# A change to a kernel

A Trainium2 kernel in Tile for eight cores. Each change is traced through the code before it is run; then its result is given, and at the end why.

## The reference

~~~python
import numpy as np
import jax
import jax.numpy as jnp
def _softmax(x, axis=-1):
    return jax.nn.softmax(x, axis=axis)
def _gelu(x):
    return jax.nn.gelu(x, approximate=True)
def _silu(x):
    return jax.nn.silu(x)
def _sigmoid(x):
    return jax.nn.sigmoid(x)
def _layernorm(x, axis=-1, eps=1e-05):
    m = jnp.mean(x, axis=axis, keepdims=True)
    v = jnp.var(x, axis=axis, keepdims=True)
    return (x - m) / jnp.sqrt(v + eps)
def _scatter_add(tgt, idx, src, axis=0):
    return tgt.at[idx].add(src)
def _segment_sum(src, seg, n):
    return jax.ops.segment_sum(src, seg, n)
kernel_name = 'mk_adaln_d1_jaxref_r8_cdbb3a'
def setup_float32(seed: int=0):
    np.random.seed(seed)
    _w = jnp.asarray
    def _L0_attn_setup():
        import jax, jax.numpy as jnp
        import numpy as np
        B, S, HID, QK, H = (2, 256, 256, 256, 16)
        DK, DV = (QK // H, HID // H)
        EPS = 1e-05
        key = jax.random.key(0)
        ks = jax.random.split(key, 8)
        sd = 1.0 / np.sqrt(HID)
        inp = {'x': jax.random.normal(ks[0], (B, S, HID), jnp.float32), 'wq': jax.random.normal(ks[1], (HID, QK), jnp.float32) * sd, 'bq': jnp.zeros((QK,), jnp.float32), 'wk': jax.random.normal(ks[2], (HID, QK), jnp.float32) * sd, 'bk': jnp.zeros((QK,), jnp.float32), 'wv': jax.random.normal(ks[3], (HID, HID), jnp.float32) * sd, 'bv': jnp.zeros((HID,), jnp.float32), 'wg': jax.random.normal(ks[4], (HID, HID), jnp.float32) * sd, 'bg': jnp.zeros((HID,), jnp.float32), 'wo': jax.random.normal(ks[5], (HID, HID), jnp.float32) * sd, 'bo': jnp.zeros((HID,), jnp.float32), 'gn_w': jnp.ones((HID,), jnp.float32), 'gn_b': jnp.zeros((HID,), jnp.float32), 'gamma': 1.0 - jnp.exp(jnp.linspace(-np.log(32.0), -np.log(512.0), H)).astype(jnp.float32)}
        return inp
    _L0_attn_in = _L0_attn_setup()
    def _L0_ffn_setup():
        import jax, jax.numpy as jnp
        import numpy as np
        NUM_EXPERTS = 8
        TOP_K = 2
        EMB = 256
        MLP = 512
        B, S = (4, 128)
        key = jax.random.key(0)
        ks = jax.random.split(key, 5)
        scale_x = 1.0
        return {'x': jax.random.normal(ks[0], (B, S, EMB), dtype=jnp.float32), 'gate_kernel': jax.random.normal(ks[1], (EMB, NUM_EXPERTS), dtype=jnp.float32) / np.sqrt(EMB), 'w0_kernel': jax.random.normal(ks[2], (NUM_EXPERTS, EMB, MLP), dtype=jnp.float32) / np.sqrt(EMB), 'w1_kernel': jax.random.normal(ks[3], (NUM_EXPERTS, EMB, MLP), dtype=jnp.float32) / np.sqrt(EMB), 'wo_kernel': jax.random.normal(ks[4], (NUM_EXPERTS, MLP, EMB), dtype=jnp.float32) / np.sqrt(MLP)}
    _L0_ffn_in = _L0_ffn_setup()
    _L0_c = _w((lambda *s: np.random.randn(*s).astype(np.float32) * 0.05)(4, 256))
    _L0_wmod = _w((lambda *s: np.random.randn(*s).astype(np.float32) * 0.05)(256, 6 * 256) * 256 ** (-0.5))
    _d = {'L0_attn_x': _L0_attn_in['x'], 'L0_attn_wq': _L0_attn_in['wq'], 'L0_attn_bq': _L0_attn_in['bq'], 'L0_attn_wk': _L0_attn_in['wk'], 'L0_attn_bk': _L0_attn_in['bk'], 'L0_attn_wv': _L0_attn_in['wv'], 'L0_attn_bv': _L0_attn_in['bv'], 'L0_attn_wg': _L0_attn_in['wg'], 'L0_attn_bg': _L0_attn_in['bg'], 'L0_attn_wo': _L0_attn_in['wo'], 'L0_attn_bo': _L0_attn_in['bo'], 'L0_attn_gn_w': _L0_attn_in['gn_w'], 'L0_attn_gn_b': _L0_attn_in['gn_b'], 'L0_attn_gamma': _L0_attn_in['gamma'], 'L0_ffn_gate_kernel': _L0_ffn_in['gate_kernel'], 'L0_ffn_w0_kernel': _L0_ffn_in['w0_kernel'], 'L0_ffn_w1_kernel': _L0_ffn_in['w1_kernel'], 'L0_ffn_wo_kernel': _L0_ffn_in['wo_kernel'], 'L0_c': _L0_c, 'L0_wmod': _L0_wmod}
    _x0 = _d['L0_attn_x']
    _d['L0_attn_x'] = jax.random.normal(jax.random.fold_in(jax.random.key(0), 1), (4, 512, 256), dtype=_x0.dtype)
    del _x0
    return _d
def reference_float32(L0_attn_x, L0_attn_wq, L0_attn_bq, L0_attn_wk, L0_attn_bk, L0_attn_wv, L0_attn_bv, L0_attn_wg, L0_attn_bg, L0_attn_wo, L0_attn_bo, L0_attn_gn_w, L0_attn_gn_b, L0_attn_gamma, L0_ffn_gate_kernel, L0_ffn_w0_kernel, L0_ffn_w1_kernel, L0_ffn_wo_kernel, L0_c, L0_wmod):
    def _L0_attn_ref(x, wq, bq, wk, bk, wv, bv, wg, bg, wo, bo, gn_w, gn_b, gamma):
        import jax, jax.numpy as jnp
        import numpy as np
        B, S, HID, QK, H = (2, 256, 256, 256, 16)
        DK, DV = (QK // H, HID // H)
        EPS = 1e-05
        b, s, hid = x.shape
        h = gamma.shape[0]
        dk = wq.shape[1] // h
        dv = hid // h
        q = (x @ wq + bq).reshape(b, s, h, dk).transpose(0, 2, 1, 3)
        k = (x @ wk + bk).reshape(b, s, h, dk).transpose(0, 2, 1, 3)
        v = (x @ wv + bv).reshape(b, s, h, dv).transpose(0, 2, 1, 3)
        idx = jnp.arange(s)
        diff = idx[:, None] - idx[None, :]
        expn = jnp.maximum(diff, 0).astype(x.dtype)
        dmask = jnp.where(diff >= 0, gamma[:, None, None] ** expn, 0.0)
        scores = jnp.einsum('bhnd,bhmd->bhnm', q, k) * dmask
        ret = jnp.einsum('bhnm,bhmv->bhnv', scores, v)
        mean = ret.mean(axis=(2, 3), keepdims=True)
        var = ((ret - mean) ** 2).mean(axis=(2, 3), keepdims=True)
        norm = (ret - mean) * jax.lax.rsqrt(var + EPS)
        norm = norm * gn_w.reshape(h, dv)[None, :, None, :] + gn_b.reshape(h, dv)[None, :, None, :]
        ro = norm.transpose(0, 2, 1, 3).reshape(b, s, hid)
        gate = jax.nn.silu(x @ wg + bg)
        out = gate * ro @ wo + bo
        return out
    def _L0_ffn_ref(x, gate_kernel, w0_kernel, w1_kernel, wo_kernel):
        import jax, jax.numpy as jnp
        import numpy as np
        NUM_EXPERTS = 8
        TOP_K = 2
        EMB = 256
        MLP = 512
        B, S = (4, 128)
        gate_logits = jnp.einsum('bsd,de->bse', x, gate_kernel)
        top_k_weights, top_k_indices = jax.lax.top_k(gate_logits, TOP_K)
        top_k_weights = jax.nn.softmax(top_k_weights.astype(jnp.float32), axis=-1).astype(x.dtype)
        one_hot = jax.nn.one_hot(top_k_indices, NUM_EXPERTS, dtype=x.dtype)
        combine = jnp.einsum('bsk,bske->bse', top_k_weights, one_hot)
        h0 = jnp.einsum('bsd,edm->bsem', x, w0_kernel)
        h1 = jnp.einsum('bsd,edm->bsem', x, w1_kernel)
        inter = jax.nn.silu(h0) * h1
        out = jnp.einsum('bse,bsem,emd->bsd', combine, inter, wo_kernel)
        return out
    x = L0_attn_x
    mod = (_silu(L0_c) @ L0_wmod).reshape(L0_c.shape[0], 6, 1, -1)
    sa, ca, ga, sb, cb, gb = (mod[:, 0], mod[:, 1], mod[:, 2], mod[:, 3], mod[:, 4], mod[:, 5])
    ga = (2 * (ga >= 0) - 1) * jnp.maximum(jnp.abs(ga), 0.25)
    gb = (2 * (gb >= 0) - 1) * jnp.maximum(jnp.abs(gb), 0.25)
    h = _layernorm(x, axis=-1) * (1 + ca) + sa
    x = x + ga * _L0_attn_ref(h, L0_attn_wq, L0_attn_bq, L0_attn_wk, L0_attn_bk, L0_attn_wv, L0_attn_bv, L0_attn_wg, L0_attn_bg, L0_attn_wo, L0_attn_bo, L0_attn_gn_w, L0_attn_gn_b, L0_attn_gamma)
    h = _layernorm(x, axis=-1) * (1 + cb) + sb
    x = x + gb * _L0_ffn_ref(h, L0_ffn_gate_kernel, L0_ffn_w0_kernel, L0_ffn_w1_kernel, L0_ffn_wo_kernel)
    return x
_drawn_inputs = setup_float32
def setup_float32(seed=0):
    import zlib
    import numpy as np
    out = dict(_drawn_inputs(seed))
    spreads = {'L0_attn_bq': (0.0, 0.45),
     'L0_attn_bk': (0.0, 0.39),
     'L0_attn_bv': (0.0, 0.381),
     'L0_attn_bg': (0.0, 0.438),
     'L0_attn_bo': (0.0, 0.286),
     'L0_attn_gn_w': (1.0, 0.2),
     'L0_attn_gn_b': (0.0, 0.416)}
    factors = {}
    for name, (base, spread) in spreads.items():
        noise = np.random.default_rng([zlib.crc32(name.encode()), seed]).standard_normal(out[name].shape)
        drawn = base * np.exp(spread * noise) if base else spread * noise
        out[name] = jnp.asarray(drawn.astype(out[name].dtype))
    for name, factor in factors.items():
        out[name] = (out[name] * factor).astype(out[name].dtype)
    return out
def setup_inputs():
    return {k: jnp.asarray(v).astype(jnp.bfloat16) for k, v in setup_float32(0).items()}
def reference(**inputs):
    out = reference_float32(**{k: v.astype(jnp.float32) for k, v in inputs.items()})
    return jax.tree.map(lambda v: v.astype(jnp.bfloat16), out)
~~~

## The kernel

This version passes the check below.

~~~python
import concourse.bass as bass
import concourse.tile as tile
from concourse import mybir
from concourse.libnrt import (
    PhysicalAddress,
    get_dma_mask_from_physical,
    logical_to_physical_core_id,
)
F32 = mybir.dt.float32
BF = mybir.dt.bfloat16
I32 = mybir.dt.int32
U32 = mybir.dt.uint32
ALU = mybir.AluOpType
ACT = mybir.ActivationFunctionType
ENG = mybir.EngineType
EPS = 1e-5
C = 96
def input_shard_spec():
    b = ("core_a", "core_b")
    spec = {"L0_attn_x": (b, None, None), "L0_c": (b, None)}
    for n in ("wq", "wk", "wv", "wg"):
        spec["L0_attn_" + n] = (None, "hbm")
    for n in ("bq", "bk", "bv", "bg", "gn_w", "gn_b", "gamma"):
        spec["L0_attn_" + n] = ("hbm",)
    return spec
def kernel(tc, ins, outs):
    nc = tc.nc
    A = {k.replace("L0_", "").replace("attn_", "").replace("ffn_", "f_"): v[:] for k, v in ins.items()}
    out = outs[0][:]
    pid = nc.partition_id()
    hh = pid % 2
    with (
        tc.sbuf_pool(name="cst", bufs=1) as cst,
        tc.sbuf_pool(name="wts", bufs=1) as wts,
        tc.sbuf_pool(name="act", bufs=1) as act,
        tc.sbuf_pool(name="rot", bufs=2) as rot,
    ):
        def wview(n):
            return A[n].rearrange("(k p) n -> p k n", p=128)
        GGr = act.tile([128, 2, 256], BF, name="GGr")
        abr = act.tile([128, 2], F32, name="abr")
        F = act.tile([128, 8, 512], BF, name="F")
        Fz = F[:].rearrange("p r n -> p (r n)").bitcast(U32)
        nc.vector.memset(Fz[:, 0:1024], 0)
        nc.gpsimd.memset(Fz[:, 1024:2048], 0)
        with tc.collective(replica_groups=[list(range(8))], shared_outs=[GGr[:], abr[:], F[:]], sems=4) as cc:
            with (
                tc.psum_pool(name="ps1", bufs=1) as ps1,
                tc.psum_pool(name="pp", bufs=3) as pp,
                tc.manual_schedule(),
            ):
                ps2cm = tc.psum_pool(name="ps2", bufs=1)
                ps2 = ps2cm.__enter__()
                growb = cst.tile([128, 8], BF, name="growb")
                cT = cst.tile([128, 2], BF, name="cT")
                nc.scalar.dma_start(cT[:], A["c"].rearrange("o (k p) -> p (o k)", p=128), allow_slow_non_contiguous=True)
                wmod = wts.tile([128, 2, 1536], BF, name="wmod")
                wmv = A["wmod"].rearrange("(k p) n -> p k n", p=128)
                nc.scalar.dma_start(wmod[:, :, 0:512], wmv[:, :, 0:512])
                xb = act.tile([128, 4, 256], BF, name="xb")
                xv = A["x"][0].rearrange("(t p) d -> p t d", p=128)
                for h in range(2):
                    nc.sync.dma_start(xb[:, 2 * h:2 * h + 2, :], xv[:, 2 * h:2 * h + 2, :])
                nc.sync.dma_start(growb[:], A["gamma"].partition_broadcast(128))
                wqT = wts.tile([128, 2, 128], BF, name="wqT")
                wkv = wts.tile([128, 2, 256], BF, name="wkv")
                wgT = wts.tile([128, 2, 128], BF, name="wgT")
                nc.sync.dma_start(wkv[:, :, 0:128], wview("wk"))
                nc.sync.dma_start(wqT[:], wview("wq"))
                nc.sync.dma_start(wkv[:, :, 128:256], wview("wv"))
                zr = cst.tile([128, 128], F32, name="zr")
                brow = cst.tile([128, 256], BF, name="brow")
                ones = cst.tile([128, 128], BF, name="ones")
                nc.vector.memset(ones[:], 1.0)
                nc.vector.memset(brow[:].bitcast(U32), 0)
                nc.sync.dma_start(brow[0:1, 0:128], A["bk"].rearrange("(o n) -> o n", o=1))
                nc.sync.dma_start(brow[0:1, 128:256], A["bv"].rearrange("(o n) -> o n", o=1))
                nc.sync.dma_start(wgT[:], wview("wg"))
                nc.sync.dma_start(wmod[:, :, 512:1536], wmv[:, :, 512:1536])
                wo = wts.tile([128, 2, 256], BF, name="wo")
                nc.sync.dma_start(wo[:, 0, :], A["wo"][bass.ds(hh * 128, 128), :])
                nc.sync.dma_start(wo[:, 1, :], A["wo"][bass.ds(128 - hh * 128, 128), :])
                xo = act.tile([128, 2, 256], BF, name="xo")
                nc.sync.dma_start(xo[:], A["x"][0, bass.ds(hh * 256, 256), :].rearrange("(t p) d -> p t d", p=128))
                w0 = wts.tile([128, 8, 2, 512], BF, name="w0")
                w1 = wts.tile([128, 8, 2, 512], BF, name="w1")
                w2 = wts.tile([128, 8, 4, 256], BF, name="w2")
                bob = cst.tile([128, 256], BF, name="bob")
                nc.vector.memset(bob[:].bitcast(U32), 0)
                gk = wts.tile([128, 2, 8], BF, name="gk")
                nc.sync.dma_start(bob[0:1, :], A["bo"].rearrange("(o n) -> o n", o=1))
                nc.sync.dma_start(gk[:], A["f_gate_kernel"].rearrange("(k p) n -> p k n", p=128))
                def wload(e):
                    nc.sync.dma_start(w0[:, e], A["f_w0_kernel"][e].rearrange("(k p) n -> p k n", p=128))
                    nc.sync.dma_start(w1[:, e], A["f_w1_kernel"][e].rearrange("(k p) n -> p k n", p=128))
                    nc.sync.dma_start(w2[:, e], A["f_wo_kernel"][e].rearrange("(k p) n -> p k n", p=128))
                for e in range(4):
                    wload(e)
                ident = cst.tile([128, 128], BF, name="ident")
                nc.vector.memset(ident[:], 1.0)
                cols = cst.tile([128, 6], BF, name="cols")
                colf = cst.tile([128, 6], F32, name="colf")
                gsrc = A["gamma"]
                def colload(i, n):
                    nc.gpsimd.dma_start(cols[:, i:i + 1], A[n].rearrange("(p o) -> p o", o=1), allow_slow_non_contiguous=True)
                colload(0, "bq")
                colload(1, "bk")
                nc.gpsimd.dma_start(cols[:, 2:3], bass.AP(gsrc.tensor, gsrc.offset, [[1, 8], [0, 16], [1, 1]]),
                                    allow_slow_non_contiguous=True)
                nc.gpsimd.affine_select(out=ident[:], in_=ident[:], pattern=[[1, 128]], compare_op=ALU.is_equal,
                                        fill=0.0, base=0, channel_multiplier=-1)
                ipar = cst.tile([128, 2], I32, name="ipar")
                nc.gpsimd.iota(ipar[:], pattern=[[0, 2]], base=0, channel_multiplier=1)
                mhalf = cst.tile([128, 2], F32, name="mhalf")
                nc.vector.memset(mhalf[:], -0.5)
                epsr = cst.tile([128, 1], F32, name="epsr")
                nc.vector.memset(epsr[:], 0.0)
                vb = act.tile([128, 4, 8 * 128 + 128], BF, name="vb")
                GG = act.tile([128, 2, 2, 256], BF, name="GG")
                ob = act.tile([128, 512], BF, name="ob")
                x1 = act.tile([128, 2, 256], F32, name="x1")
                D = cst.tile([128, 8, 128], BF, name="D")
                sc = cst.tile([128, 2], BF, name="sc")
                nc.scalar.activation(sc[:], cT[:], ACT.Silu)
                vbz = vb[:, 2:4, :].rearrange("p c n -> p (c n)").bitcast(F32)
                nc.scalar.activation(vbz, epsr[:, 0:1].to_broadcast([128, 1152]), ACT.Copy)
                def dscan(hs):
                    for h in range(hs.start, hs.stop):
                        nc.vector.tensor_tensor_scan(D[:, h, :], growb[:, h:h + 1].to_broadcast([128, 128]), ident[:], 0.0, ALU.mult, ALU.add)
                st = act.tile([128, 4, 6], F32, name="st")
                mv = act.tile([128, 4, 2], F32, name="mv")
                rs = act.tile([128, 4], F32, name="rs")
                xn = act.tile([128, 4, 256], BF, name="xn")
                def lnstat(t):
                    nc.vector.bn_stats(st[:, t, :], xb[:, t, :])
                    nc.vector.bn_aggr(mv[:, t, :], st[:, t, :])
                    if t % 2:
                        ts = slice(t - 1, t + 1)
                        nc.vector.tensor_scalar(rs[:, ts], mv[:, ts, 1], EPS, None, ALU.add)
                        nc.gpsimd.tensor_tensor(rs[:, ts], rs[:, ts], mhalf[:], ALU.pow)
                lnstat(0)
                lnstat(1)
                nc.gpsimd.memset(vb[:, 0:2, :].rearrange("p c n -> p (c n)").bitcast(U32), 0)
                nc.gpsimd.memset(zr[:], 0.0)
                nc.vector.tensor_scalar(ipar[:], ipar[:], 4, 1, ALU.logical_shift_right, ALU.bitwise_and)
                nc.vector.bn_stats(st[:, 2, :], xb[:, 2, :])
                nc.vector.bn_aggr(mv[:, 2, :], st[:, 2, :])
                mpar = cst.tile([128, 2], F32, name="mpar")
                bd = cst.tile([128, 128], BF, name="bd")
                bda = cst.tile([128, 128], F32, name="bda")
                tri = cst.tile([128, 128], BF, name="tri")
                itc = cst.tile([128, C], BF, name="itc")
                it8 = cst.tile([128, 8], U32, name="it8")
                scb = cst.tile([128, 2, 128], BF, name="scb")
                modc = cst.tile([128, 8], F32, name="modc")
                def sel(t, v):
                    nc.gpsimd.memset(t[:], v)
                    tv = t[:].rearrange("p (a b) -> p a b", b=16)
                    nc.gpsimd.affine_select(out=tv, in_=tv, pattern=[[-16, 8], [0, 16]], compare_op=ALU.is_ge,
                                            fill=0.0, base=0, channel_multiplier=1)
                    nc.gpsimd.affine_select(out=tv, in_=tv, pattern=[[16, 8], [0, 16]], compare_op=ALU.is_ge,
                                            fill=0.0, base=15, channel_multiplier=-1)
                def vdiag(c):
                    return vb[:, c, 0:8 * 144].rearrange("p (h x) -> p h x", x=144)[:, :, 0:16]
                dk8 = D[:, :, 127]
                Dq = cst.tile([128, 128], F32, name="Dq")
                g128 = Dq[:, 127:128]
                bqe = cst.tile([128, 2], F32, name="bqe")
                hT = act.tile([128, 2, 512], BF, name="hT")
                qeo = act.tile([128, 2, 512], BF, name="qeo")
                qd = act.tile([128, 512], BF, name="qd")
                kT = act.tile([128, 512], BF, name="kT")
                kd = act.tile([128, 3, 128], BF, name="kd")
                sb_ = act.tile([128, 3, 128], BF, name="sb_")
                st2 = act.tile([128, 4, 6], F32, name="st2")
                gab = act.tile([128, 512], F32, name="gab")
                gsg = act.tile([128, 512], F32, name="gsg")
                wos = wts.tile([128, 2, 256], BF, name="wos")
                bog = act.tile([128, 256], BF, name="bog")
                pr = ps1.tile([128, 512], F32, name="pr")
                am = [rot.tile([128, 8, 128], BF, name="am%d" % c, tag="am") for c in range(4)]
                s3 = [rot.tile([128, 512], BF, name="s3%d" % c, tag="s3") for c in range(3)]
                hs_ = [slice(0, 256), slice(256, 512)]
                def warm(n):
                    for i in range(n):
                        nc.tensor.matmul(pr[:, 0:256].rearrange("p (a n) -> p a n", a=2), ones[:],
                                         ones[:].unsqueeze(1).to_broadcast([128, 2, 128]), start=True, stop=True)
                def modcols(j0, offs):
                    pm = pp.tile([128, 4], F32, name="pm%d" % j0, tag="pp")
                    for j, off in enumerate(offs):
                        for k in range(2):
                            nc.tensor.matmul(pm[:, j:j + 1], wmod[:, k, off:off + 128], sc[:, k:k + 1],
                                             start=(k == 0), stop=(k == 1))
                    return pm
                def modcols_evac(j0, pm):
                    nc.vector.tensor_copy(modc[:, j0:j0 + 2], pm[:, 0:2])
                    nc.vector.tensor_scalar_add(modc[:, j0 + 2:j0 + 4], pm[:, 2:4], 1.0)
                def norm(h):
                    for u in (2 * h, 2 * h + 1):
                        nc.vector.tensor_scalar(xn[:, u, :], xb[:, u, :], mv[:, u, 0:1], rs[:, u:u + 1], ALU.subtract, ALU.mult)
                def transp(h):
                    pt = pp.tile([128, 2, 256], BF, name="pt%d" % h, tag="pp")
                    for k in range(2):
                        for t in range(2):
                            nc.tensor.transpose(pt[:, k, t * 128:(t + 1) * 128], xn[:, 2 * h + t, k * 128:(k + 1) * 128], ident[:])
                    for k in range(2):
                        nc.scalar.activation(hT[:, k, hs_[h]], pt[:, k, :], ACT.Identity, bias=modc[:, k:k + 1], scale=modc[:, 2 + k:3 + k])
                def projk(h):
                    pk = pp.tile([128, 256], F32, name="pk%d" % h, tag="pp")
                    for k in range(2):
                        nc.tensor.matmul(pk[:], wkv[:, k, 0:128], hT[:, k, hs_[h]], start=(k == 0), stop=(k == 1))
                    nc.vector.tensor_scalar(kT[:, hs_[h]], pk[:], colf[:, 1:2], None, ALU.add)
                def projq(h):
                    pq = pp.tile([128, 256], F32, name="pq%d" % h, tag="pp")
                    for k in range(2):
                        nc.tensor.matmul(pq[:], wqT[:, k, :], hT[:, k, hs_[h]], start=(k == 0), stop=(k == 1))
                    for par in range(2):
                        nc.scalar.activation(qeo[:, par, hs_[h]], pq[:], ACT.Identity, bias=bqe[:, par:par + 1], scale=mpar[:, par:par + 1])
                    return pq
                def qdec(h, pq):
                    n0 = 1 - h
                    nc.vector.scalar_tensor_tensor(qd[:, h * 256 + n0 * 128:h * 256 + 256].rearrange("p (c n) -> p c n", n=128),
                                                   pq[:, n0 * 128:256].rearrange("p (c n) -> p c n", n=128),
                                                   colf[:, 0:1], Dq[:].unsqueeze(1).to_broadcast([128, 2 - n0, 128]), ALU.add, ALU.mult)
                def projkv(c):
                    pkv = pp.tile([128, 256], F32, name="pkv%d" % c, tag="pp")
                    o = 0 if c < 3 else 128
                    for k in range(2):
                        nc.tensor.matmul(pkv[:, o:256], hT[:, k, c * 128:(c + 1) * 128], wkv[:, k, o:256], start=(k == 0), stop=False)
                    nc.tensor.matmul(pkv[:, o:256], ones[:], brow[:, o:256], start=False, stop=True)
                    nc.scalar.activation(vdiag(c), pkv[:, 128:256].rearrange("p (h x) -> p h x", x=16), ACT.Copy)
                    if c < 3:
                        nc.vector.tensor_tensor(kd[:, c, :].rearrange("p (h x) -> p h x", x=16), pkv[:, 0:128].rearrange("p (h x) -> p h x", x=16),
                                                dk8.unsqueeze(2).to_broadcast([128, 8, 16]), ALU.mult)
                def projg(h):
                    pg = pp.tile([128, 256], F32, name="pg%d" % h, tag="pp")
                    for k in range(2):
                        nc.tensor.matmul(pg[:], wgT[:, k, :], hT[:, k, hs_[h]], start=(k == 0), stop=(k == 1))
                    nc.scalar.activation(GG[:, h, 1, :], pg[:], ACT.Silu, bias=colf[:, 3:4])
                def state(c):
                    pu = pp.tile([128, 128], F32, name="pu%d" % c, tag="pp")
                    nc.tensor.matmul(pu[:], kd[:, c, :], vdiag(c), start=True, stop=True)
                    if c == 0:
                        nc.vector.tensor_tensor(sb_[:, 0, :], pu[:], bd[:], ALU.mult)
                    else:
                        um = rot.tile([128, 128], F32, name="um")
                        nc.vector.tensor_tensor(um[:], pu[:], bd[:], ALU.mult)
                        nc.vector.scalar_tensor_tensor(sb_[:, c, :], sb_[:, c - 1, :], g128, um[:], ALU.mult, ALU.add)
                def scores(c):
                    cs = slice(c * 128, (c + 1) * 128)
                    pA = ps2.tile([128, 2, 512], F32, name="psA%d" % c, tag="sA")
                    pB = ps2.tile([128, 2, 512], F32, name="psB%d" % c, tag="sB")
                    for i in range(4):
                        r = slice(32 * i, 32 * i + 32)
                        nc.tensor.matmul((pA, pB)[i // 2][:, i % 2, 0:256].rearrange("p (a n) -> p a n", a=2), kT[r, cs], qeo[r, :, cs], start=True, stop=True,
                                         tile_position=(32 * i, 0))
                    return pA, pB
                def maskA(c, pA):
                    nc.vector.tensor_tensor(am[c][:, 0:4, :].rearrange("p (i a) n -> p i (a n)", a=2), pA[:, :, 0:256],
                                            D[:, 0:4, :].rearrange("p (i a) n -> p i (a n)", a=2), ALU.mult)
                def maskB(c, pB):
                    if c == 3:
                        nc.vector.tensor_tensor(am[c][:, 4:8, :].rearrange("p (i a) n -> p i (a n)", a=2), pB[:, :, 0:256],
                                                D[:, 4:8, :].rearrange("p (i a) n -> p i (a n)", a=2), ALU.mult)
                    else:
                        nc.scalar.activation(s3[c][:].rearrange("p (i m) -> p i m", i=2), pB[:, :, 0:256], ACT.Copy)
                        nc.gpsimd.tensor_tensor(am[c][:, 4:8, :].rearrange("p a n -> p (a n)"), s3[c][:], D[:, 4:8, :].rearrange("p a n -> p (a n)"), ALU.mult)
                def score(c):
                    pA, pB = scores(c)
                    maskA(c, pA)
                    maskB(c, pB)
                def retn(c):
                    cs = slice(c * 128, (c + 1) * 128)
                    if c:
                        nc.tensor.matmul(pr[:, cs], sb_[:, c - 1, :], qd[:, cs], start=True, stop=False)
                    for h in range(8):
                        nc.tensor.matmul(pr[:, cs], vb[:, c, h * 128:(h + 1) * 128], am[c][:, h, :], start=(c == 0 and h == 0), stop=(h == 7))
                    nc.vector.bn_stats(st2[:, c, :], pr[:, cs])
                def sqmean(a, b):
                    s3v = st2[:, a:b, :].rearrange("p c (h s) -> p (c h) s", s=3)
                    nc.vector.scalar_tensor_tensor(s3v[:, :, 0], s3v[:, :, 1], 64.0, s3v[:, :, 1], ALU.mult, ALU.mult)
                    if a == 0:
                        nc.vector.tensor_scalar(st2[:, 0, 0:1], st2[:, 0, 0:1], 512.0 * EPS, None, ALU.add)
                def gprod(a, b):
                    h = a // 2
                    g = slice(a % 2 * 128, a % 2 * 128 + (b - a) * 128)
                    nc.vector.tensor_tensor(GG[:, h, 0, g], pr[:, a * 128:b * 128], GG[:, h, 1, g], ALU.mult)
                def modrow(g):
                    gs = slice(g * 256, g * 256 + 256)
                    off = (512, 1280)[g]
                    pgm = pp.tile([128, 256], F32, name="pgm%d" % g, tag="pp")
                    for k in range(2):
                        nc.tensor.matmul(pgm[:], scb[:, k, :], wmod[:, k, off:off + 256], start=(k == 0), stop=(k == 1))
                    nc.scalar.activation(gab[:, gs], pgm[:], ACT.Abs, scale=2.0)
                    return pgm
                def modrow_evac(g, pgm, part=None):
                    gs = slice(g * 256, g * 256 + 256)
                    if part != 1:
                        nc.vector.tensor_scalar(gsg[:, gs], pgm[:], 0.0, 0.5, ALU.is_ge, ALU.subtract)
                    if part != 0:
                        nc.vector.scalar_tensor_tensor(gab[:, gs], gab[:, gs], 0.5, gsg[:, gs], ALU.max, ALU.mult)
                warm(12)
                modcols_evac(0, modcols(0, (0, 128, 256, 384)))
                warm(4)
                norm(0)
                nc.vector.tensor_copy(mpar[:, 1:2], ipar[:, 0:1])
                nc.vector.tensor_copy(colf[:, 0:3], cols[:, 0:3])
                lnstat(3)
                nc.vector.tensor_scalar(mpar[:, 0:1], mpar[:, 1:2], -1.0, 1.0, ALU.mult, ALU.add)
                nc.vector.tensor_scalar(bqe[:], mpar[:], colf[:, 0:1], None, ALU.mult)
                colload(3, "bg")
                colload(4, "gn_w")
                colload(5, "gn_b")
                transp(0)
                dscan(slice(0, 4))
                norm(1)
                warm(5)
                projk(0)
                pq0 = projq(0)
                nc.vector.tensor_tensor_scan(Dq[:], colf[:, 2:3].to_broadcast([128, 128]), zr[:], 1.0, ALU.mult, ALU.add)
                transp(1)
                qdec(0, pq0)
                dscan(slice(4, 8))
                score(0)
                warm(2)
                nc.vector.tensor_copy(scb[:], sc[:].unsqueeze(2).to_broadcast([128, 2, 128]))
                projk(1)
                pq1 = projq(1)
                projkv(0)
                warm(3)
                nc.vector.tensor_copy(colf[:, 3:6], cols[:, 3:6])
                sel(bd, 1.0)
                qdec(1, pq1)
                score(1)
                projkv(1)
                nc.scalar.activation(bda[:], bd[:], ACT.Copy, scale=1.0 / 8192.0)
                state(0)
                retn(0)
                pgm0 = modrow(0)
                projkv(2)
                score(2)
                projkv(3)
                state(1)
                retn(1)
                state(2)
                pA3, pB3 = scores(3)
                projg(0)
                nc.gpsimd.iota(it8[:], pattern=[[1, 8]], base=0, channel_multiplier=0, allow_small_or_imprecise_dtypes=True)
                nc.gpsimd.iota(itc[:], pattern=[[1, C]], base=1, channel_multiplier=0, allow_small_or_imprecise_dtypes=True)
                nc.gpsimd.memset(tri[:], 1.0)
                nc.gpsimd.affine_select(out=tri[:], in_=tri[:], pattern=[[1, 128]], compare_op=ALU.is_ge,
                                        fill=0.0, base=0, channel_multiplier=-1)
                nc.gpsimd.memset(bog[:].bitcast(U32), 0)
                maskA(3, pA3)
                retn(2)
                projg(1)
                maskB(3, pB3)
                gprod(0, 2)
                pm4 = modcols(4, (768, 896, 1024, 1152))
                pgm1 = modrow(1)
                ps2cm.__exit__(None, None, None)
                ps3cm = tc.psum_pool(name="ps3", bufs=1)
                ps3 = ps3cm.__enter__()
                pas = [ps3.tile([128, 256], F32, name="pa%d" % t)[:] for t in range(2)]
                pxt = [ps3.tile([128, 256], F32, name="pxt%d" % k)[:] for k in range(2)]
                kbs = [slice(0, 128), slice(128, 256)]
                sqmean(0, 3)
                modrow_evac(0, pgm0, 0)
                retn(3)
                sqmean(3, 4)
                gprod(2, 4)
                modcols_evac(4, pm4)
                pst = pp.tile([128, 24], F32, name="pst", tag="pp")
                nc.tensor.matmul(pst[:], bda[:], st2[:].rearrange("p c s -> p (c s)"), start=True, stop=True)
                for t in range(2):
                    nc.tensor.matmul(pas[t], ident[:], xo[:, t, :], start=True, stop=False)
                for k in range(2):
                    for t in range(2):
                        nc.tensor.matmul(pxt[k][:, kbs[t]], xo[:, t, kbs[k]], ident[:], start=(t == 0), stop=False)
                warm(4)
                ab = act.tile([128, 4], F32, name="ab")
                gm = act.tile([128, 3], F32, name="gm")
                def pair(dst, src, sem):
                    for arm in tc.SwitchCoreId([ENG.Pool]):
                        peer = arm.logical ^ 1
                        pp_ = logical_to_physical_core_id(peer, arm.node_id_4)
                        pa = PhysicalAddress.from_phys(pp_, node_id=arm.node_id_4)
                        mask = get_dma_mask_from_physical(arm.pa.phys, pp_)
                        cc.remote_dma(dst, src(peer % 2), remote_sem=sem, pid=pa.pnc, routing_id=pa.rid, dma_engine_mask=mask)
                        if sem is cc.sems[3]:
                            for sm, d in ((cc.sems[0], GGr), (sem, abr)):
                                cc.wait_inc(sm, bin(mask).count("1"), acquire=[d[:]])
                pair(GGr[:], lambda q: GG[:, q, :, :], cc.sems[0])
                nc.vector.tensor_reduce(gm[:], pst[:].rearrange("p (c s) -> p s c", s=3), mybir.AxisListType.X, ALU.add)
                nc.vector.scalar_tensor_tensor(ab[:, 3:4], gm[:, 1:2], -4096.0, gm[:, 1:2], ALU.mult, ALU.mult)
                nc.vector.scalar_tensor_tensor(ab[:, 2:3], gm[:, 0:1], gm[:, 2:3], ab[:, 3:4], ALU.add, ALU.add)
                nc.gpsimd.tensor_tensor(ab[:, 2:3], ab[:, 2:3], mhalf[:, 0:1], ALU.pow)
                gks = wts.tile([128, 2, 8], BF, name="gks")
                sbb = wts.tile([128, 2, 128], BF, name="sbb")
                rc = act.tile([128, 2, 8], F32, name="rc")
                nc.vector.tensor_scalar(ab[:, 3:4], gm[:, 1:2], -64.0, None, ALU.mult)
                modrow_evac(0, pgm0, 1)
                nc.vector.tensor_tensor(gks[:], gk[:], modc[:, 6:8].unsqueeze(2).to_broadcast([128, 2, 8]), ALU.mult)
                nc.vector.tensor_tensor(ab[:, 0:1], ab[:, 2:3], colf[:, 4:5], ALU.mult)
                nc.vector.scalar_tensor_tensor(ab[:, 1:2], ab[:, 3:4], ab[:, 0:1], colf[:, 5:6], ALU.mult, ALU.add)
                pair(abr[:], lambda q: ab[:, 0:2], cc.sems[3])
                for j in range(2):
                    nc.gpsimd.tensor_tensor(wos[:, j, :], wo[:, j, :], gab[:, 0:256], ALU.mult)
                nc.vector.tensor_copy(sbb[:], modc[:, 4:6].unsqueeze(2).to_broadcast([128, 2, 128]))
                nc.vector.tensor_tensor(bog[0:1, :], bob[0:1, :], gab[0:1, 0:256], ALU.mult)
                prc = pp.tile([128, 2, 8], F32, name="prc", tag="pp")
                for k in range(2):
                    nc.tensor.matmul(prc[:, 0, :], ones[:], gks[:, k, :], start=(k == 0), stop=(k == 1))
                for k in range(2):
                    nc.tensor.matmul(prc[:, 1, :], sbb[:, k, :], gk[:, k, :], start=(k == 0), stop=(k == 1))
                warm(6)
                Gn = act.tile([128, 2, 256], BF, name="Gn")
                gb_ = act.tile([128, 2, 256], BF, name="gb")
                GGf = GG[:].rearrange("p h j n -> p (h j n)")
                def gnorm(i, raw, gate, v):
                    nc.vector.tensor_scalar(gb_[:, i, :], gate, v[:, 1:2], None, ALU.mult)
                    nc.vector.scalar_tensor_tensor(Gn[:, i, :], raw, v[:, 0:1], gb_[:, i, :], ALU.mult, ALU.add)
                gnorm(0, GGf[:, bass.ds(hh * 512, 256)], GGf[:, bass.ds(hh * 512 + 256, 256)], ab)
                for t in range(2):
                    nc.tensor.matmul(pas[t], ones[:], bog[:], start=False, stop=False)
                for k in range(2):
                    nc.tensor.matmul(pxt[k].rearrange("p (a n) -> p a n", a=2), bog[:, kbs[k]],
                                     ones[:].unsqueeze(1).to_broadcast([128, 2, 128]), start=False, stop=False)
                nc.vector.tensor_copy(rc[:], prc[:])
                nc.gpsimd.memset(w0[0:1, 4:8, 0, 0:1], 0.0)
                for e in range(4, 8):
                    wload(e)
                pl = pp.tile([128, 2, 8], F32, name="pl", tag="pp")
                st3 = act.tile([128, 2, 6], F32, name="st3")
                mv3 = act.tile([128, 2, 2], F32, name="mv3")
                rs3 = act.tile([128, 2], F32, name="rs3")
                nmr = act.tile([128, 2], F32, name="nmr")
                xn2 = act.tile([128, 2, 256], BF, name="xn2")
                x1T = act.tile([128, 2, 256], BF, name="x1T")
                lg = act.tile([128, 2, 8], F32, name="lg")
                mc = act.tile([128, 2, 8], F32, name="mc")
                for t in range(2):
                    nc.tensor.matmul(pas[t], Gn[:, 0, kbs[t]], wos[:, 0, :], start=False, stop=False)
                for k in range(2):
                    nc.tensor.matmul(pxt[k], wos[:, 0, kbs[k]], Gn[:, 0, :], start=False, stop=False)
                gnorm(1, GGr[:, 0, :], GGr[:, 1, :], abr)
                for t in range(2):
                    nc.tensor.matmul(pas[t], Gn[:, 1, kbs[t]], wos[:, 1, :], start=False, stop=True)
                    nc.vector.bn_stats(st3[:, t, :], pas[t])
                for k in range(2):
                    nc.tensor.matmul(pxt[k], wos[:, 1, kbs[k]], Gn[:, 1, :], start=False, stop=True)
                    nc.scalar.activation(x1T[:, k, :], pxt[k], ACT.Copy)
                for t in range(2):
                    nc.scalar.activation(x1[:, t, :], pas[t], ACT.Copy)
                for t in range(2):
                    nc.vector.bn_aggr(mv3[:, t, :], st3[:, t, :])
                nc.vector.tensor_scalar(rs3[:], mv3[:, :, 1], EPS, None, ALU.add)
                nc.gpsimd.tensor_tensor(rs3[:], rs3[:], mhalf[:], ALU.pow)
                nc.vector.tensor_tensor(mc[:], rc[:, 0:1, :].to_broadcast([128, 2, 8]), mv3[:, :, 0:1].to_broadcast([128, 2, 8]), ALU.mult)
                warm(2)
                modrow_evac(1, pgm1, 0)
                for t in range(2):
                    for k in range(2):
                        nc.tensor.matmul(pl[:, t, :], x1T[:, k, kbs[t]], gks[:, k, :], start=(k == 0), stop=(k == 1))
                nc.vector.tensor_tensor(lg[:], pl[:], mc[:], ALU.subtract)
                nc.vector.tensor_tensor(lg[:], lg[:], rs3[:].unsqueeze(2).to_broadcast([128, 2, 8]), ALU.mult)
                nc.vector.tensor_tensor(lg[:], lg[:], rc[:, 1:2, :].to_broadcast([128, 2, 8]), ALU.add)
                nc.gpsimd.tensor_tensor(nmr[:], mv3[:, :, 0], rs3[:], ALU.mult)
                nc.gpsimd.tensor_scalar(nmr[:], nmr[:], -1.0, None, ALU.mult)
                for t in range(2):
                    nc.scalar.activation(xn2[:, t, :], pas[t], ACT.Identity, bias=nmr[:, t:t + 1], scale=rs3[:, t:t + 1])
                warm(9)
                m8 = act.tile([128, 2, 8], F32, name="m8")
                i8 = act.tile([128, 2, 8], U32, name="i8")
                for t in range(2):
                    nc.vector.max(m8[:, t, :], lg[:, t, :])
                for t in range(2):
                    nc.vector.max_index(i8[:, t, :], m8[:, t, :], lg[:, t, :])
                eq = act.tile([128, 2, 2, 8], BF, name="eq")
                nc.vector.tensor_tensor(eq[:], it8[:].unsqueeze(1).unsqueeze(1).to_broadcast([128, 2, 2, 8]),
                                        i8[:, :, 0:2].unsqueeze(3).to_broadcast([128, 2, 2, 8]), ALU.is_equal)
                psr = pp.tile([128, 2, 8], F32, name="psr", tag="pp")
                for j in range(2):
                    nc.tensor.matmul(psr[:, 0, :], tri[:], eq[:, 0, j, :], start=(j == 0), stop=(j == 1))
                for j in range(2):
                    nc.tensor.matmul(psr[:, 1, :], ones[:], eq[:, 0, j, :], start=(j == 0), stop=False)
                    nc.tensor.matmul(psr[:, 1, :], tri[:], eq[:, 1, j, :], start=False, stop=(j == 1))
                sel = act.tile([128, 2, 8], BF, name="sel")
                nc.vector.tensor_tensor(sel[:], eq[:, :, 0, :], eq[:, :, 1, :], ALU.add)
                warm(6)
                cnt = act.tile([128, 1], I32, name="cnt")
                xgm = act.tile([128, 1], F32, name="xgm")
                dm = act.tile([128, 2], F32, name="dm")
                nc.vector.tensor_tensor(dm[:], m8[:, :, 0], m8[:, :, 1], ALU.subtract)
                th = act.tile([128, 2], F32, name="th")
                nc.scalar.activation(th[:], dm[:], ACT.Tanh, scale=0.5)
                slot = act.tile([128, 2, 8], BF, name="slot")
                nc.vector.tensor_tensor(slot[:], psr[:], sel[:], ALU.mult)
                nc.vector.tensor_reduce(xgm[:], psr[:, 1, :], mybir.AxisListType.X, ALU.max)
                nc.vector.tensor_copy(cnt[:], xgm[:])
                ps3cm.__exit__(None, None, None)
            with (
                tc.psum_pool(name="pq", bufs=2) as pq,
                tc.manual_schedule(),
            ):
                h2T = act.tile([128, 2, 256], BF, name="h2T")
                P = act.tile([128, 2, 8, C], BF, name="P")
                Pw = act.tile([128, 2, 8, C], BF, name="Pw")
                comb = act.tile([128, 2, 8], F32, name="comb")
                w12 = act.tile([128, 2, 2], F32, name="w12")
                eqw = act.tile([128, 2, 2, 8], F32, name="eqw")
                def pbuild(a, b):
                    for t in range(2):
                        nc.vector.tensor_tensor(P[:, t, a:b, :], itc[:].unsqueeze(1).to_broadcast([128, b - a, C]),
                                                slot[:, t, a:b].unsqueeze(2).to_broadcast([128, b - a, C]), ALU.is_equal)
                def weights():
                    nc.vector.tensor_scalar(w12[:, :, 0], th[:], 0.5, 0.5, ALU.mult, ALU.add)
                    nc.vector.tensor_scalar(w12[:, :, 1], th[:], -0.5, 0.5, ALU.mult, ALU.add)
                    nc.vector.tensor_tensor(eqw[:].rearrange("p t j e -> p (t j) e"), eq[:].rearrange("p t j e -> p (t j) e"),
                                            w12[:].rearrange("p t j -> p (t j)").unsqueeze(2).to_broadcast([128, 4, 8]), ALU.mult)
                    nc.vector.tensor_tensor(comb[:], eqw[:, :, 0, :], eqw[:, :, 1, :], ALU.add)
                def pwbuild(g):
                    for t in range(2):
                        nc.gpsimd.tensor_tensor(Pw[:, t, 4 * g:4 * g + 4, :], P[:, t, 4 * g:4 * g + 4, :],
                                                comb[:, t, 4 * g:4 * g + 4].unsqueeze(2).to_broadcast([128, 4, C]), ALU.mult)
                xgT = act.tile([128, 2, 8, C], BF, name="xgT")
                PT = act.tile([C, 8, 256], BF, name="PT")
                po = [pq.tile([128, 256], F32, name="po%d" % t, tag="o") for t in range(2)]
                ysb = act.tile([C, 8, 256], BF, name="ysb")
                inters = {}
                ys = {}
                def gath(a, b):
                    es = slice(a, b)
                    for k, tag in ((0, "a"), (1, "b")):
                        pg_ = pq.tile([128, b - a, C], F32, name="pg%d%d" % (a, k), tag=tag)
                        for t in range(2):
                            nc.tensor.matmul(pg_[:], xn2[:, t, k * 128:(k + 1) * 128], P[:, t, es, :], start=(t == 0), stop=(t == 1))
                        for u, w in (((0, 1), (1, b - a)) if a == 0 else ((0, b - a),)):
                            if k == 0:
                                nc.scalar.activation(xgT[:, k, a + u:a + w, :], pg_[:, u:w, :], ACT.Identity, bias=modc[:, 4 + k:5 + k], scale=modc[:, 6 + k:7 + k])
                            else:
                                nc.vector.tensor_scalar(xgT[:, k, a + u:a + w, :], pg_[:, u:w, :], modc[:, 6 + k:7 + k], modc[:, 4 + k:5 + k], ALU.mult, ALU.add)
                def ptr(g):
                    ptt = pq.tile([C, 4, 256], BF, name="ptt%d" % g, tag="y")
                    for j in range(4):
                        for t in range(2):
                            nc.tensor.transpose(ptt[:, j, t * 128:(t + 1) * 128], Pw[:, t, 4 * g + j, :], ident[:])
                    nc.scalar.activation(PT[:, 4 * g:4 * g + 4, :], ptt[:], ACT.Copy)
                def ffn(e):
                    p0 = pq.tile([128, 4, C], F32, name="p0%d" % e, tag="a")
                    p1 = pq.tile([128, 4, C], F32, name="p1%d" % e, tag="b")
                    for w, p in ((w0, p0), (w1, p1)):
                        for m in range(4):
                            for k in range(2):
                                nc.tensor.matmul(p[:, m, :], w[:, e, k, m * 128:(m + 1) * 128], xgT[:, k, e, :], start=(k == 0), stop=(k == 1))
                    s0 = rot.tile([128, 4, C], BF, name="s0%d" % e, tag="s0")
                    nc.scalar.activation(s0[:], p0[:], ACT.Silu)
                    inters[e] = rot.tile([128, 4, C], BF, name="in%d" % e, tag="inter")
                    nc.vector.tensor_tensor(inters[e][:], p1[:], s0[:], ALU.mult)
                def yout(e):
                    py = pq.tile([C, 256], F32, name="py%d" % e, tag="y")
                    for m in range(4):
                        nc.tensor.matmul(py[:], inters[e][:, m, :], w2[:, e, m, :], start=(m == 0), stop=(m == 3))
                    ys[e] = ysb[:, e, :]
                    nc.vector.tensor_tensor(ys[e], py[:], gab[0:C, 256:512], ALU.mult)
                def cmb(e):
                    for t in range(2):
                        nc.tensor.matmul(po[t][:], PT[:, e, t * 128:(t + 1) * 128], ys[e], start=(e == 0), stop=(e == 7))
                def overflow():
                    with tc.If(nv > C, preferred_fallthrough_block=False):
                        cov = act.tile([128, 2, 8], F32, name="cov")
                        nc.vector.tensor_scalar(cov[:], slot[:], float(C) + 0.5, None, ALU.is_ge)
                        nc.vector.tensor_tensor(cov[:], cov[:], comb[:], ALU.mult)
                        for t in range(2):
                            pt2 = pq.tile([128, 2, 128], BF, name="pt2%d" % t, tag="y")
                            for k in range(2):
                                nc.tensor.transpose(pt2[:, k, :], xn2[:, t, k * 128:(k + 1) * 128], ident[:])
                            for k in range(2):
                                nc.vector.tensor_scalar(h2T[:, k, t * 128:(t + 1) * 128], pt2[:, k, :], modc[:, 6 + k:7 + k], modc[:, 4 + k:5 + k], ALU.mult, ALU.add)
                        with tc.For_i(0, 8) as e:
                            inter = rot.tile([128, 4, 256], BF, name="fint", tag="fint")
                            for m in range(4):
                                p0 = pq.tile([128, 256], F32, name="fp0%d" % m, tag="a")
                                p1 = pq.tile([128, 256], F32, name="fp1%d" % m, tag="b")
                                for w, p in ((w0, p0), (w1, p1)):
                                    for k in range(2):
                                        nc.tensor.matmul(p[:], w[:, bass.ds(e, 1), k, m * 128:(m + 1) * 128].rearrange("p o n -> p (o n)"), h2T[:, k, :],
                                                         start=(k == 0), stop=(k == 1))
                                s0 = rot.tile([128, 256], BF, name="fs0%d" % m, tag="fs0")
                                nc.scalar.activation(s0[:], p0[:], ACT.Silu)
                                nc.vector.tensor_tensor(inter[:, m, :], p1[:], s0[:], ALU.mult)
                            for t in range(2):
                                py = pq.tile([128, 256], F32, name="fpy%d" % t, tag="y")
                                for m in range(4):
                                    nc.tensor.matmul(py[:], inter[:, m, t * 128:(t + 1) * 128], w2[:, bass.ds(e, 1), m, :].rearrange("p o n -> p (o n)"),
                                                     start=(m == 0), stop=(m == 3))
                                yg = rot.tile([128, 256], F32, name="fyg%d" % t, tag="fyg")
                                nc.vector.tensor_tensor(yg[:], py[:], gab[:, 256:512], ALU.mult)
                                nc.vector.scalar_tensor_tensor(x1[:, t, :], yg[:], cov[:, t, bass.ds(e, 1)], x1[:, t, :], ALU.mult, ALU.add)
                pbuild(0, 2)
                gath(0, 2)
                pbuild(2, 5)
                nv = nc.values_load(cnt[127:128, 0:1], min_val=0, max_val=256)
                ffn(0)
                gath(2, 5)
                weights()
                pwbuild(0)
                ffn(1)
                pbuild(5, 8)
                gath(5, 8)
                pwbuild(1)
                modrow_evac(1, pgm1, 1)
                yout(0)
                ffn(2)
                yout(1)
                ptr(0)
                ffn(3)
                yout(2)
                cmb(0)
                ffn(4)
                yout(3)
                ptr(1)
                cmb(1)
                cmb(2)
                for e in range(5, 8):
                    ffn(e)
                    yout(e - 1)
                    cmb(e - 2)
                yout(7)
                cmb(6)
                overflow()
                cmb(7)
                for t in range(2):
                    nc.vector.tensor_tensor(ob[:, t * 256:(t + 1) * 256], po[t][:], x1[:, t, :], ALU.add)
            for arm in tc.SwitchCoreId([ENG.Pool]):
                me = arm.logical % 8
                root = arm.logical - me
                def m_of(r):
                    return get_dma_mask_from_physical(logical_to_physical_core_id(root + r, arm.node_id_4),
                                                      logical_to_physical_core_id(root, arm.node_id_4))
                pa = PhysicalAddress.from_phys(logical_to_physical_core_id(root, arm.node_id_4), node_id=arm.node_id_4)
                for t in range(2):
                    cc.remote_dma(F[:, me, t * 256:(t + 1) * 256], ob[:, t * 256:(t + 1) * 256], remote_sem=cc.sems[1 + t], pid=pa.pnc, routing_id=pa.rid, dma_engine_mask=m_of(me))
                if me == 0:
                    for t in range(2):
                        cc.wait_inc(cc.sems[1 + t], sum(bin(m_of(r)).count("1") for r in range(8)), acquire=[F[:, :, t * 256:(t + 1) * 256]])
        ov = out.rearrange("b s d -> (b s) d").rearrange("(r t p) d -> p t r d", t=2, p=128)
        for t in range(2):
            for h in range(2):
                (nc.sync if h else nc.scalar).dma_start(ov[:, t, 4 * h:4 * h + 4], F[:, 4 * h:4 * h + 4, t * 256:(t + 1) * 256])
~~~

## The check

Each version is built for the chip and then run in the instruction-level simulator with its race detector on. The run must end, and the outputs must be finite and agree with the reference within bounds. A version can fail by a data race, a semaphore race, a deadlock, NaN or inf, wrong values, a read of memory that it has not written, or a refusal by the build. The simulator fills memory that was never written with NaN and refuses most reads of bytes that still belong to an earlier tile. Tile gives a tile its slot at its first write; tiles of one tag take their slots in the order in which the code first writes them, while other ready work may be reordered; a deadlock over slots is found when the kernel is built. The race detector takes semaphore waits and drains, with what follows from them, as order. Queue order serves between TensorE's matmuls and transposes, except in the row-tile case below; on another engine it does not order a compute instruction's write after an earlier compute instruction's read, whatever the distance. It also counts as data races, when nothing orders them, two engines on one PSUM bank and 32-partition quadrant, reads included; two matmuls from different row tiles of one tiling mode into one bank and quadrant; and two Pool instructions in which different Q7 cores both read or both write the same 16 partitions, the cores being counted from each operand's start partition. A wait on an engine's compute instruction covers its earlier compute instructions. Most reads of SBUF or PSUM bytes last written under another tensor's name are refused, padding included.

## Change 1, to the kernel above

~~~diff
--- before.py
+++ after.py
@@ -519,10 +519,10 @@
                     nc.vector.tensor_tensor(eqw[:].rearrange("p t j e -> p (t j) e"), eq[:].rearrange("p t j e -> p (t j) e"),
                                             w12[:].rearrange("p t j -> p (t j)").unsqueeze(2).to_broadcast([128, 4, 8]), ALU.mult)
                     nc.vector.tensor_tensor(comb[:], eqw[:, :, 0, :], eqw[:, :, 1, :], ALU.add)
-                def pwbuild(g):
+                def pwbuild(a, b):
                     for t in range(2):
-                        nc.gpsimd.tensor_tensor(Pw[:, t, 4 * g:4 * g + 4, :], P[:, t, 4 * g:4 * g + 4, :],
-                                                comb[:, t, 4 * g:4 * g + 4].unsqueeze(2).to_broadcast([128, 4, C]), ALU.mult)
+                        nc.gpsimd.tensor_tensor(Pw[:, t, a:b, :], P[:, t, a:b, :],
+                                                comb[:, t, a:b].unsqueeze(2).to_broadcast([128, b - a, C]), ALU.mult)
                 xgT = act.tile([128, 2, 8, C], BF, name="xgT")
                 PT = act.tile([C, 8, 256], BF, name="PT")
                 po = [pq.tile([128, 256], F32, name="po%d" % t, tag="o") for t in range(2)]
@@ -604,28 +604,28 @@
                 ffn(0)
                 gath(2, 5)
                 weights()
-                pwbuild(0)
                 ffn(1)
+                yout(0)
+                pwbuild(0, 4)
                 pbuild(5, 8)
-                gath(5, 8)
-                pwbuild(1)
-                modrow_evac(1, pgm1, 1)
-                yout(0)
                 ffn(2)
                 yout(1)
-                ptr(0)
+                gath(5, 8)
+                pwbuild(4, 8)
+                modrow_evac(1, pgm1, 1)
                 ffn(3)
                 yout(2)
-                cmb(0)
+                ptr(0)
                 ffn(4)
                 yout(3)
+                cmb(0)
+                cmb(1)
                 ptr(1)
-                cmb(1)
-                cmb(2)
                 for e in range(5, 8):
                     ffn(e)
                     yout(e - 1)
-                    cmb(e - 2)
+                    cmb(e - 3)
+                cmb(5)
                 yout(7)
                 cmb(6)
                 overflow()
~~~

### Trace

1. The diff, in its order.
   - `pwbuild(g)` becomes `pwbuild(a, b)`. The slices `4 * g:4 * g + 4` of Pw, P and comb become `a:b`, and the broadcast count becomes `b - a`.
   - `pwbuild(0)` after `weights()` goes. `yout(0)` and `pwbuild(0, 4)` now follow `ffn(1)`. This touches ysb expert 0, tag "y", gab and Pw.
   - `gath(5, 8)`, `pwbuild(1)`, `modrow_evac(1, pgm1, 1)` move from before `yout(0)` to after `yout(1)`. They touch tags "a" and "b", xgT 5:8, Pw 4:8 and gab[:, 256:512].
   - `ptr(0)` moves from after `yout(1)` to after `yout(2)` (tag "y", PT 0:4).
   - `cmb(0)` and `cmb(1)` follow `yout(3)`, and `ptr(1)` comes after them. The loop's `cmb(e - 2)` becomes `cmb(e - 3)`, and `cmb(5)` is added before `yout(7)`. These touch the two po banks.

2. Does `pwbuild` keep its shapes? With (0, 4) and (4, 8), `b - a` is 4, the former literal. The operands stay [128, 4, 96] on Pool, all in SBUF. Readiness: P 0:4 comes from `pbuild(0, 2)` and `pbuild(2, 5)`; P 4:8 needs `pbuild(2, 5)` and `pbuild(5, 8)`. The new order is weights, ffn(1), yout(0), pwbuild(0, 4), pbuild(5, 8), ffn(2), yout(1), gath(5, 8), pwbuild(4, 8). comb is written in `weights()`. Every source is written earlier in the code.

3. Does each ffn have its xgT? ffn(0) and ffn(1) use `gath(0, 2)`. ffn(2), ffn(3) and ffn(4) use `gath(2, 5)`. ffn(5) is the first to need `gath(5, 8)`, which now stands before ffn(3). P 5:8 is written before that gather.

4. Can the PSUM tags lock up? Pool pq holds tags o, a, b, y with two buffers each, and the largest tile is one bank. `ptt` is 4*256*2 = 2048 B, `p0` is 4*96*4 = 1536 B, and pg for three experts is 1152 B. That makes 8 banks, as before.
   - Tag "a" first writes: pg00, p00, pg20, p01, p02, pg50, p03, and so on. The third, pg20, needs pg00 released by its ScalarE evacuation, which depends on earlier matmuls. p02 needs pg20 released, p03 needs p02 released by Silu. Each release lies earlier in the code. Tag "b" mirrors this with VectorE readers.
   - Tag "y": py0, py1, py2, ptt0, py3, ptt1, py4, and so on. ptt0 takes py1's slot, which VectorE's multiply in `yout(1)` frees; py3 takes py2's. ptt1 takes ptt0's slot, freed by the ScalarE copy of `ptr(0)`. No tile waits on something behind itself.

5. The "inter" and "s0" tags hold two each. in2 (ffn(2)) needs in0 released by `yout(0)`'s matmuls, which now come earlier than ffn(2) still. in3 needs yout(1), in4 needs yout(2), in5 needs yout(3), each placed before. No cycle.

6. Is every combine issued once, with its operands? By hand: cmb(0), cmb(1), then e=5 gives cmb(2), e=6 gives cmb(3), e=7 gives cmb(4), then cmb(5), cmb(6), overflow, cmb(7). All eight occur, `start=(e == 0)` first and `stop=(e == 7)` last. cmb(0) to cmb(3) need PT 0:4 from `ptr(0)`, which precedes them; cmb(4) to cmb(7) need `ptr(1)`, also before. ysb 5 is written in `yout(5)` at e=6 and ysb 6 in `yout(6)` at e=7, ahead of their use. The group's bits are cleared once per po bank, in cmb(0), and each po has its own bank.

7. Does the moved `modrow_evac(1, pgm1, 1)` touch the closed pool pp? With part 1, `if part != 1` is false, so pgm1 is not read; only `if part != 0` runs. It executes `gab = max(gab, 0.5) * gsg` in place on columns 256:512, gsg having come from the part-0 call in the first block.

8. Who reads gab[:, 256:512]? `yout(e)` has `nc.vector.tensor_tensor(ys[e], py[:], gab[0:C, 256:512], ALU.mult)`. Before the change, the part-1 write stood ahead of `yout(0)`. Now the order of the code is yout(0), yout(1), then the write, then yout(2). Could scheduling restore the old order? Tile's dependencies follow the traced order: reads in yout(0) and yout(1) precede the write, so the write must wait for them. They therefore read the previous contents, on every schedule.

9. What are those contents? `modrow(1)` wrote `nc.scalar.activation(gab[:, gs], pgm[:], ACT.Abs, scale=2.0)`, that is |2·gb|: initialised and finite, so neither NaN nor an unwritten read. The intended value is max(|2gb|, 0.5) times (is_ge − 0.5), hence ±0.5 times at least 0.5, a gate of at least 0.25 in magnitude with sign.

10. How large is the gap? c has scale 0.05, so silu(c) is about 0.025. wmod has scale 0.05/16, about 0.003. A sum of 256 products is about 16*0.025*0.003, near 0.00125, so |2gb| is about 0.0025. Experts 0 and 1 are multiplied by roughly 0.0025, positive, in place of ±0.25: their contribution all but disappears.

11. Does it reach the output? ysb 0 and 1 feed `cmb(0)` and `cmb(1)` into po, which is added to x1 for `ob`. Two of eight experts with top-2 routing touch a bit under half of the tokens (1 − 6·5/(8·7), about 46%). An expert output near 0.5, weight near 0.5 to 0.7 and gate 0.25 leaves an error near 0.07 to 0.1 per element against outputs near 1. The bounds are not printed, but the error is many times bf16 rounding and systematic.

12. Is the new write-after-read on gab a race? Both sides are on VectorE, where queue order does not serve. Tile tracks WAR through its access history and makes the semaphores, and this region has no critical section. The write has its wait; no race is indicated.

13. Weighing. Slots, shapes and readiness all close, and nothing forecasts a hang, a refusal or NaN. The certain fault is steps 8 to 11: `yout(0)` and `yout(1)` consume the gate before its clamp and sign are applied. The run is expected to end with finite outputs that differ from the reference. The remaining doubt is only whether the bounds are loose enough to admit an error of that size.

Verdict before the run: it gives wrong values (chance of passing: 4 in 100).

### Result

The version gave wrong values.

~~~text
AssertionError: relative error 5.718572e-02 > 2e-2
assert 0.0571857190399589 < 0.02
~~~

## Trying a fix

Steps 8 to 11 found this fault: `yout(0)` and `yout(1)` read `gab[:, 256:512]` before `modrow_evac(1, pgm1, 1)` clamps and signs it, so experts 0 and 1 nearly vanish. The message's relative error 5.718572e-02 against 2e-2 is that loss. The evacuation must precede `yout(0)`.

~~~diff
--- before.py
+++ after.py
@@ -606,4 +606,5 @@
                 weights()
                 ffn(1)
+                modrow_evac(1, pgm1, 1)
                 yout(0)
                 pwbuild(0, 4)
@@ -613,5 +614,4 @@
                 gath(5, 8)
                 pwbuild(4, 8)
-                modrow_evac(1, pgm1, 1)
                 ffn(3)
                 yout(2)
~~~

All eight `yout` calls now read the finished gate, as in the passing kernel. With part 1 the call reads only `gab` and `gsg`, both written in the first block, so its earlier place needs nothing new and takes no slot. The reordered gathers, transposes and combines keep their operands, and every `cmb` is issued once. A hidden second error in that reordering is the small remaining risk. Chance of passing: 95 in 100.

The patched version passed the check.

The run confirms that finishing the gate before `yout(0)` brings the output within the bound; the patched version was not run on a chip. The patch cures the fault. It gives up only the late place of `modrow_evac(1, pgm1, 1)`; the other reorderings stay. Its two hunks are one move. The remaining reader of `gab[:, 256:512]`, in `overflow()`, already follows the write, so the code shows no other place to mend.

## Why change 1 failed

The deciding rule comes from the code: `gab[:, 256:512]` is finished in place, so every reader must follow the finishing write in the traced order. Tile orders conflicting accesses as the code traces them and therefore preserves a wrong order too. Before the change the call stood just before `yout(0)`, ahead of every reader. A chip would compute the same wrong values, since the instruction order itself is wrong.

The trace in hindsight. The forecast was right, and by the real cause; step 8 decided it. The result settles the doubt of step 13: the error lies above the bound. Step 11's error size rested on a guessed expert output near 0.5, and its own factors multiply to about 0.06 to 0.09, slightly under the 0.07 to 0.1 it states. That the other reorderings are sound, as steps 4 to 6 argue, is supported by the patched version, which keeps them and passes.

To carry over. When calls are reordered around a buffer that is finished in place by a later step, list every reader of that buffer and check that the finishing write stands, in the traced order, before the first one that needs the finished value.
